# A change to a kernel

A Trainium2 kernel in Tile for eight cores. Each change is traced through the code before it is run; then its result is given, and at the end why.

## The inputs

From the reference program:

~~~python
kernel_name = 'mk_seq_postln_d1_jaxref_r4_1978d0'
~~~

The reference program's inputs, by name, type and shape, before any split over the cores:

~~~text
L0_attn_x: bfloat16 [4, 1024, 256]
L0_attn_Wq: bfloat16 [256, 256]
L0_attn_Wk: bfloat16 [256, 256]
L0_attn_Wv: bfloat16 [256, 256]
L0_attn_Wfc: bfloat16 [256, 256]
L0_ffn_router_weight: bfloat16 [32, 256]
L0_ffn_router_bias: bfloat16 [32]
L0_ffn_gate_w: bfloat16 [32, 128, 256]
L0_ffn_up_w: bfloat16 [32, 128, 256]
L0_ffn_down_w: bfloat16 [32, 256, 128]
L0_ffn_shared_gate_w: bfloat16 [256, 256]
L0_ffn_shared_up_w: bfloat16 [256, 256]
L0_ffn_shared_down_w: bfloat16 [256, 256]
~~~

## The kernel

This version passes the check below. Lines that stand in the diff are not repeated here, as marked.

~~~python
import concourse.bass as bass
from concourse import mybir
from concourse.masks import make_identity
BF = mybir.dt.bfloat16
F32 = mybir.dt.float32
F16 = mybir.dt.float16
I32 = mybir.dt.int32
AF = mybir.ActivationFunctionType
OP = mybir.AluOpType
# ... lines 10 to 29 stand in the diff
        else:
            nc.scalar.activation(out[:, j, :], h(j), AF.Identity, bias=nm[:, j:j + 1], scale=rs[:, j:j + 1])
def kernel(tc, ins, outs):
    nc = tc.nc
    out = outs[0]
    V, A, G, PE = nc.vector, nc.scalar, nc.gpsimd, nc.tensor
    x = ins["L0_attn_x"][:, :, :].rearrange("a b c -> (a b) c")
    gw = ins["L0_ffn_gate_w"][:, :, :].rearrange("e i h -> (e i) h")
    uw = ins["L0_ffn_up_w"][:, :, :].rearrange("e i h -> (e i) h")
    dw = ins["L0_ffn_down_w"][:, :, :].rearrange("e h i -> (e h) i")
    with tc.sbuf_pool(name="sb", bufs=1) as sb, tc.sbuf_pool(name="sm", bufs=1) as sm, \
            tc.tile_pool(name="dr", bufs=1, space=bass.MemoryType.DRAM) as dr, tc.sbuf_pool(name="wk", bufs=3) as wk:
        abp = tc.sbuf_pool(name="ab", bufs=1)
        ab = abp.__enter__()
        xp_ = ab.tile([128, 4, 256], BF, name="xp_")
        wq = ab.tile([128, 2, 256], BF, name="wq")
        wkk = ab.tile([128, 2, 256], BF, name="wkk")
        wv = ab.tile([128, 2, 256], BF, name="wv")
        rb1 = sm.tile([128, 32], BF, name="rb1")
        A.dma_start(out=xp_[:], in_=x.rearrange("(j p) c -> p j c", p=128))
        nc.sync.dma_start(out=wq[:], in_=ins["L0_attn_Wq"][:, :].rearrange("(b p) c -> p b c", p=128))
        A.dma_start(out=wkk[:], in_=ins["L0_attn_Wk"][:, :].rearrange("(b p) c -> p b c", p=128))
        nc.sync.dma_start(out=wv[:], in_=ins["L0_attn_Wv"][:, :].rearrange("(b p) c -> p b c", p=128))
        A.dma_start(out=rb1[:], in_=ins["L0_ffn_router_bias"][:].unsqueeze(0).to_broadcast([128, 32]))
        xT = sb.tile([128, 2, 512], BF, name="xT")
        WqkT = ab.tile([128, 2, 512], BF, name="WqkT")
        WvP = ab.tile([128, 2, 16, 2, 16], BF, name="WvP")
        WfT = ab.tile([128, 2, 256], BF, name="WfT")
        WrT = sb.tile([128, 2, 32], BF, name="WrT")
        sgT = sb.tile([128, 2, 256], BF, name="sgT")
        suT = sb.tile([128, 2, 256], BF, name="suT")
        sdT = sb.tile([128, 2, 256], BF, name="sdT")
        GT = sb.tile([128, 2, 4096], BF, name="GT")
        UT = sb.tile([128, 2, 4096], BF, name="UT")
        DT = sb.tile([128, 8192], BF, name="DT")
        tr = nc.sync.dma_start_transpose
        tr(out=WfT[:], in_=ins["L0_attn_Wfc"][:, :])
        tr(out=WrT[:], in_=ins["L0_ffn_router_weight"][:, :])
        tr(out=sgT[:], in_=ins["L0_ffn_shared_gate_w"][:, :])
        tr(out=suT[:], in_=ins["L0_ffn_shared_up_w"][:, :])
        tr(out=sdT[:], in_=ins["L0_ffn_shared_down_w"][:, :])
        for ck in range(8):
            r5 = slice(512 * ck, 512 * ck + 512)
            r10 = slice(1024 * ck, 1024 * ck + 1024)
            tr(out=GT[:, :, r5], in_=gw[r5, :])
            tr(out=UT[:, :, r5], in_=uw[r5, :])
            tr(out=DT[:, r10].unsqueeze(1), in_=dw[r10, :])
        idb = sb.tile([128, 128], BF, name="idb")
        make_identity(nc, idb[:])
        pi = sm.tile([128, 1], I32, name="pi")
        G.iota(pi[:], pattern=[[0, 1]], base=0, channel_multiplier=1)
        WfP = ab.tile([128, 2, 16, 256], BF, name="WfP")
        G.memset(WfP[:].rearrange("p a b c -> p (a b c)").bitcast(F32), 0.0)
        wz = ab.tile([128, 512], BF, name="wz")
        V.memset(wz[:], 0.0)
        mag = sm.tile([128, 4], F32, name="mag")
        V.memset(mag[:], -0.5)
        dum = sm.tile([128, 4], F32, name="dum")
        A.activation(dum[:], mag[:], AF.Exp)
        idh = sb.tile([128, 128], F16, name="idh")
        V.tensor_copy(idh[:], idb[:])
        pb = sm.tile([128, 2], I32, name="pb")
        V.tensor_single_scalar(out=pb[:, 0:1], in_=pi[:], scalar=1, op=OP.bitwise_and)
        V.tensor_single_scalar(out=pb[:, 1:2], in_=pi[:], scalar=16, op=OP.bitwise_and)
        mo = sm.tile([128, 2], F32, name="mo")
        ms = sm.tile([128, 2], F32, name="ms")
        V.tensor_copy(mo[:, 1:2], pb[:, 0:1])
        V.tensor_scalar(out=ms[:, 1:2], in0=pb[:, 1:2], scalar1=0.0625, scalar2=None, op0=OP.mult)
        V.tensor_scalar(out=mo[:, 0:1], in0=mo[:, 1:2], scalar1=-1.0, scalar2=1.0, op0=OP.mult, op1=OP.add)
        V.tensor_scalar(out=ms[:, 0:1], in0=ms[:, 1:2], scalar1=-1.0, scalar2=1.0, op0=OP.mult, op1=OP.add)
        wfd = dr.tile([256, 256], BF, name="wfd")
        G.dma_start(out=wfd[:, :].rearrange("(k p) o -> p k o", p=128), in_=WfT[:])
        for j in range(4):
            for s2 in range(2):
                G.dma_start(out=WfP[32 * j + 16 * s2:32 * j + 16 * s2 + 16, s2],
                            in_=wfd[:, :].rearrange("(h d) o -> d h o", d=16))
        ng = sm.tile([128, 32], I32, name="ng")
        G.iota(ng[:], pattern=[[1, 32]], base=0, channel_multiplier=0)
        nidx = sm.tile([128, 32], F32, name="nidx")
        G.tensor_scalar(out=nidx[:], in0=ng[:], scalar1=-1e-30, scalar2=None, op0=OP.mult)
        io32 = sm.tile([32, 32], F32, name="io32")
        G.tensor_copy(io32[:], ng[0:32, :])
        ecol = sm.tile([32, 1], F16, name="ecol")
        G.tensor_copy(ecol[:], pi[0:32, :])
        tri = sm.tile([32, 32], F16, name="tri")
# ... lines 115 to 124 stand in the diff
            def bank(shape, dt, name, b):
                return pa.tile(shape, dt, tag=name, name=name, offset=2048 * b)
# ... lines 127 to 160 stand in the diff
                        if T == 0 and o == 1:
# ... lines 162 to 410 stand in the diff
~~~

## The check

Each version is built for the chip and then run in the instruction-level simulator with its race detector on. The run must end, and the outputs must be finite and agree with the reference within bounds. A version can fail by a data race, a semaphore race, a deadlock, NaN or inf, wrong values, a read of memory that it has not written, or a refusal by the build. The simulator fills memory that was never written with NaN and refuses most reads of bytes that still belong to an earlier tile. Tile gives a tile its slot at its first write; tiles of one tag take their slots in the order in which the code first writes them, while other ready work may be reordered; a deadlock over slots is found when the kernel is built. The race detector takes semaphore waits and drains, with what follows from them, as order. Queue order serves between TensorE's matmuls and transposes, except in the row-tile case below; on another engine it does not order a compute instruction's write after an earlier compute instruction's read, whatever the distance. It also counts as data races, when nothing orders them, two engines on one PSUM bank and 32-partition quadrant, reads included; two matmuls from different row tiles of one tiling mode into one bank and quadrant; and two Pool instructions in which different Q7 cores both read or both write the same 16 partitions, the cores being counted from each operand's start partition. A wait on an engine's compute instruction covers its earlier compute instructions. Most reads of SBUF or PSUM bytes last written under another tensor's name are refused, padding included.

## Change 1, to the kernel above

~~~diff
--- before.py
+++ after.py
@@ -10,20 +10,20 @@
 AX = mybir.AxisListType
 def input_shard_spec():
     return {"L0_attn_x": (("core_a", "core_b"), "hbm", None)}
-def layernorm(nc, sm, h, out, mag, tag):
-    st = sm.tile([128, 4, 6], F32, name="st" + tag)
-    mv = sm.tile([128, 4, 2], F32, name="mv" + tag)
-    for j in range(4):
+def layernorm(nc, sm, h, out, mag, tag, nb=4):
+    st = sm.tile([128, nb, 6], F32, name="st" + tag)
+    mv = sm.tile([128, nb, 2], F32, name="mv" + tag)
+    for j in range(nb):
         nc.vector.bn_stats(out=st[:, j, :], in_=h(j))
-    for j in range(4):
+    for j in range(nb):
         nc.vector.bn_aggr(out=mv[:, j, :], in_=st[:, j, :])
-    ve = sm.tile([128, 4], F32, name="ve" + tag)
+    ve = sm.tile([128, nb], F32, name="ve" + tag)
     nc.vector.tensor_scalar(out=ve[:], in0=mv[:, :, 1], scalar1=1e-5, scalar2=None, op0=OP.add)
-    rs = sm.tile([128, 4], F32, name="rs" + tag)
-    nc.gpsimd.tensor_tensor(out=rs[:], in0=ve[:], in1=mag[:], op=OP.pow)
-    nm = sm.tile([128, 4], F32, name="nm" + tag)
+    rs = sm.tile([128, nb], F32, name="rs" + tag)
+    nc.gpsimd.tensor_tensor(out=rs[:], in0=ve[:], in1=mag[:, 0:nb], op=OP.pow)
+    nm = sm.tile([128, nb], F32, name="nm" + tag)
     nc.vector.scalar_tensor_tensor(out=nm[:], in0=mv[:, :, 0], scalar=-1.0, in1=rs[:], op0=OP.mult, op1=OP.mult)
-    for j in range(4):
+    for j in range(nb):
         if j % 2:
             nc.vector.tensor_scalar(out=out[:, j, :], in0=h(j), scalar1=mv[:, j, 0:1], scalar2=rs[:, j:j + 1],
                                     op0=OP.subtract, op1=OP.mult)
@@ -115,10 +115,18 @@
         G.memset(tri[:], 1.0)
         G.affine_select(out=tri[:], in_=tri[:], pattern=[[1, 32]], compare_op=OP.is_gt, fill=0.0, base=0,
                         channel_multiplier=-1)
+        m4 = sm.tile([32, 1], F32, name="m4")
+        G.tensor_scalar(out=m4[:], in0=pi[0:32, :], scalar1=3.5, scalar2=None, op0=OP.is_gt)
+        sel4 = sm.tile([32, 4, 128], F16, name="sel4")
+        G.memset(sel4[:].rearrange("p a b -> p (a b)"), 1.0)
+        G.affine_select(out=sel4[:], in_=sel4[:], pattern=[[-1, 4], [0, 128]], compare_op=OP.is_equal, fill=0.0, base=0,
+                        channel_multiplier=1)
         on1 = sm.tile([128, 1], F16, name="on1")
         G.memset(on1[:], 1.0)
         rb = sm.tile([128, 32], F32, name="rb")
-        G.tensor_copy(rb[:], rb1[:])
+        G.tensor_scalar(out=rb[:], in0=rb1[:], scalar1=0.5, scalar2=None, op0=OP.add)
+        gs = sm.tile([128, 4, 8], F32, name="gs")
+        G.memset(gs[:].rearrange("p j g -> p (j g)"), -1e30)
         x1h = sb.tile([128, 4, 256], F16, name="x1h")
         x1T = sb.tile([128, 2, 512], F16, name="x1T")
         with tc.psum_pool(name="pa", bufs=1) as pa:
@@ -127,34 +135,43 @@
             wm = bank([128, 512], F32, "wm", 3)
             for _ in range(6):
                 PE.matmul(wm[:], lhsT=wz[:, 0:128], rhs=wz[:], start=True, stop=True)
-            tp = [bank([128, 1024], BF, f"tp{i}", i) for i in range(3)]
-            for j in range(4):
-                for k in range(2):
-                    PE.transpose(tp[0][:, 512 * k + 128 * j:512 * k + 128 * j + 128], xp_[:, j, 128 * k:128 * k + 128],
-                                 idb[:])
-            V.tensor_copy(xT[:].rearrange("p k r -> p (k r)"), tp[0][:])
-            for w, o in ((wq, 0), (wkk, 256)):
+            ET = mybir.EngineType
+            with tc.manual_schedule(engines={ET.PE, ET.DVE, ET.Activation}):
+                tp = [bank([128, 1024], BF, f"tp{i}", i) for i in range(3)]
+                for j in range(4):
+                    for k in range(2):
+                        PE.transpose(tp[0][:, 512 * k + 128 * j:512 * k + 128 * j + 128],
+                                     xp_[:, j, 128 * k:128 * k + 128], idb[:])
+                for w, o in ((wq, 0), (wkk, 256)):
+                    for b in range(2):
+                        for k in range(2):
+                            PE.transpose(tp[1][:, 512 * k + o + 128 * b:512 * k + o + 128 * b + 128],
+                                         w[:, b, 128 * k:128 * k + 128], idb[:])
+                V.tensor_copy(xT[:].rearrange("p k r -> p (k r)"), tp[0][:])
+                A.copy(WqkT[:, 0], tp[1][:, 0:512])
+                V.tensor_copy(WqkT[:, 1], tp[1][:, 512:1024])
                 for b in range(2):
                     for k in range(2):
-                        PE.transpose(tp[1][:, 512 * k + o + 128 * b:512 * k + o + 128 * b + 128],
-                                     w[:, b, 128 * k:128 * k + 128], idb[:])
-            A.copy(WqkT[:, 0], tp[1][:, 0:512])
-            V.tensor_copy(WqkT[:, 1], tp[1][:, 512:1024])
-            for b in range(2):
-                for k in range(2):
-                    PE.transpose(tp[2][:, 256 * k + 128 * b:256 * k + 128 * b + 128], wv[:, b, 128 * k:128 * k + 128],
-                                 idb[:])
-            V.tensor_copy(WvP[:].rearrange("p k t o d -> p (k t) o d"),
-                          tp[2][:, 0:512].rearrange("p (t d) -> p t d", d=16).unsqueeze(2).to_broadcast([128, 32, 2, 16]))
-            xq = xT[:].rearrange("p k (q T) -> p k T q", T=4)
-            qk = [bank([128, 512], F32, f"qk{T}", 4 + T) for T in range(4)]
-            QKp = ab.tile([128, 4, 2, 16, 2, 16], F16, name="QKp")
-            QKT = ab.tile([128, 4, 2, 32, 16], F16, name="QKT")
-            K2 = ab.tile([128, 4, 16, 16], F16, name="K2")
-            with tc.manual_schedule(engines={mybir.EngineType.DVE}):
-                for T in range(4):
-                    for k in range(2):
-                        PE.matmul(qk[T][:], lhsT=xq[:, k, T], rhs=WqkT[:, k, :], start=(k == 0), stop=(k == 1))
+                        PE.transpose(tp[2][:, 256 * k + 128 * b:256 * k + 128 * b + 128],
+                                     wv[:, b, 128 * k:128 * k + 128], idb[:])
+                V.tensor_copy(WvP[:].rearrange("p k t o d -> p (k t) o d"),
+                              tp[2][:, 0:512].rearrange("p (t d) -> p t d", d=16).unsqueeze(2)
+                              .to_broadcast([128, 32, 2, 16]))
+                xq = xT[:].rearrange("p k (q T) -> p k T q", T=4)
+                qk = [bank([128, 512], F32, f"qk{T}", 4 + T) for T in range(4)]
+                QKp = ab.tile([128, 4, 2, 16, 2, 16], F16, name="QKp")
+                QKT = ab.tile([128, 4, 2, 32, 16], F16, name="QKT")
+                K2 = ab.tile([128, 4, 16, 16], F16, name="K2")
+                VT = ab.tile([128, 64, 2, 16], F16, name="VT")
+                V2 = ab.tile([128, 64, 32], F16, name="V2")
+                P = ab.tile([128, 2, 4, 8, 16], F16, name="P")
+                Pn = ab.tile([128, 2, 4, 8, 16], F16, name="Pn")
+                PT = ab.tile([128, 2, 4, 4, 32], F16, name="PT")
+                at = ab.tile([128, 16, 4, 4, 4], F16, name="at")
+                xc = xT[:].rearrange("p k (b c n) -> p k c b n", c=4, n=16)
+                S = [None, None]
+                rz = [None, None]
+                def evac(T):
                     for o in range(2):
                         dst = QKp[:, T, :, :, o, :].rearrange("p a h d -> p (a h) d")
                         src = qk[T][:].rearrange("p (n d) -> p n d", d=16)
@@ -162,249 +179,331 @@
                             V.tensor_scalar(out=dst, in0=src, scalar1=mo[:, o:o + 1], scalar2=None, op0=OP.mult)
                         else:
                             A.activation(dst, src, AF.Copy, scale=mo[:, o:o + 1])
-                    V.transpose(QKT[:, T].rearrange("p a i h -> p a h i"), QKp[:, T].rearrange("p a h o d -> p a h (o d)"))
-                    if T % 2 == 1:
-                        kv = QKT[:, T - 1:T + 1, 1].rearrange("p T (i o) h -> p T i o h", o=2)
-                        V.tensor_tensor(out=K2[:, T - 1:T + 1], in0=kv[:, :, :, 0], in1=kv[:, :, :, 1], op=OP.add)
-            vv = [bank([128, 4, 128], F32, f"vv{i}", i) for i in range(4)]
-            VT = ab.tile([128, 64, 2, 16], F16, name="VT")
-            V2 = ab.tile([128, 64, 32], F16, name="V2")
-            xc = xT[:].rearrange("p k (b c n) -> p k c b n", c=4, n=16)
-            for t in range(16):
+                def turn(T):
+                    V.transpose(QKT[:, T].rearrange("p a i h -> p a h i"),
+                                QKp[:, T].rearrange("p a h o d -> p a h (o d)"))
+                def pairs(T):
+                    kv = QKT[:, T:T + 2, 1].rearrange("p T (i o) h -> p T i o h", o=2)
+                    V.tensor_tensor(out=K2[:, T:T + 2], in0=kv[:, :, :, 0], in1=kv[:, :, :, 1], op=OP.add)
+                def scores(hf):
+                    S[hf] = bank([128, 4, 512], F32, f"S{hf}", 4 * hf)
+                    for Tl in range(2):
+                        T = 2 * hf + Tl
+                        for sp in range(2):
+                            for s2 in range(2):
+                                for c in range(4):
+                                    for j in range(4):
+                                        i = 16 * s2 + 4 * c + 2 * sp
+                                        pj = slice(32 * j, 32 * j + 32)
+                                        q = (Tl * 2 + sp) * 2 + s2
+                                        PE.matmul(S[hf][32 * c:32 * c + 32, j, 16 * q:16 * q + 16],
+                                                  lhsT=QKT[pj, T, 0, i:i + 2, :], rhs=K2[pj, T, i // 2, :],
+                                                  start=(q == 0), stop=False, tile_position=(32 * j, 32 * c),
+                                                  skip_group_check=True)
+                def view(hf):
+                    return S[hf][:, :, 0:128].rearrange("p j (q t) -> p j q t", t=16)
+                def rowmax(hf):
+                    m = wk.tile([128, 4, 8], F16, tag="m", name="m")
+                    V.tensor_reduce(out=m[:], in_=view(hf), axis=AX.X, op=OP.max, negate=True)
+                    for j in range(4):
+                        PE.matmul(S[hf][:, j, 0:128], lhsT=idh[:], rhs=m[:, j].unsqueeze(2).to_broadcast([128, 8, 16]),
+                                  start=False, stop=True, skip_group_check=True)
+                def rowsum(hf):
+                    z = wk.tile([128, 4, 8], F32, tag="z", name="z")
+                    V.tensor_reduce(out=z[:], in_=P[:, hf], axis=AX.X, op=OP.add)
+                    rz[hf] = wk.tile([128, 4, 8], F32, tag="rz", name="rz")
+                    V.reciprocal(rz[hf][:], z[:])
+                def norm(hf):
+                    V.tensor_tensor(out=Pn[:, hf], in0=P[:, hf],
+                                    in1=rz[hf][:].unsqueeze(3).to_broadcast([128, 4, 8, 16]), op=OP.mult)
+                    V.transpose(PT[:, hf], Pn[:, hf].rearrange("p j (q s) t -> p j q (s t)", s=2))
+                def turn_v(hf):
+                    V.transpose(V2[:].rearrange("p (b T) n -> p b T n", T=4)[:, :, 2 * hf:2 * hf + 2],
+                                VT[:].rearrange("p (b T) s t -> p b T (s t)", T=4)[:, :, 2 * hf:2 * hf + 2])
+                def attend(hf):
+                    O = bank([128, 4, 512], F32, f"O{hf}", 4 * hf)
+                    for Tl in range(2):
+                        T = 2 * hf + Tl
+                        for sp in range(2):
+                            for o in range(2):
+                                for j in range(4):
+                                    for c in range(4):
+                                        pc = slice(32 * c, 32 * c + 32)
+                                        q = (Tl * 2 + sp) * 2 + o
+                                        PE.matmul(O[32 * j:32 * j + 32, c, 16 * q:16 * q + 16],
+                                                  lhsT=V2[pc, j * 16 + sp * 8 + o * 4 + T, :],
+                                                  rhs=PT[pc, hf, j, Tl * 2 + sp, 16 * o:16 * o + 16],
+                                                  start=True, stop=True, tile_position=(32 * c, 32 * j),
+                                                  skip_group_check=True)
+                    return O
+                def keep(hf, O):
+                    for Tl in range(2):
+                        A.copy(at[:, :, :, :, 2 * hf + Tl].rearrange("p h c n -> p c n h"),
+                               O[:, :, 64 * Tl:64 * Tl + 64].rearrange("p c (n h) -> p c n h", h=16))
                 for k in range(2):
-                    for c in range(4):
-                        PE.matmul(vv[t // 4][32 * c:32 * c + 32, t % 4, :], lhsT=WvP[:, k, t].rearrange("p o d -> p (o d)"),
-                                  rhs=xc[:, k, c], start=(k == 0), stop=(k == 1), tile_position=(0, 32 * c),
-                                  skip_group_check=True)
-                if t % 4 == 3:
-                    src = vv[t // 4][:].rearrange("p t (j s n) -> p t j s n", s=2, n=16)
-                    dst = VT[:].rearrange("p (j n) s t -> p t j s n", n=16)
-                    for s2 in range(2):
-                        A.activation(dst[:, t - 3:t + 1, :, s2], src[:, :, :, s2], AF.Copy, scale=ms[:, s2:s2 + 1])
-            P = ab.tile([128, 2, 4, 8, 16], F16, name="P")
-            Pn = ab.tile([128, 2, 4, 8, 16], F16, name="Pn")
-            PT = ab.tile([128, 2, 4, 4, 32], F16, name="PT")
-            at = ab.tile([128, 16, 4, 4, 4], F16, name="at")
-            for hf in range(2):
-                S = bank([128, 4, 512], F32, f"S{hf}", 4 - 4 * hf)
-                for Tl in range(2):
-                    T = 2 * hf + Tl
-                    for sp in range(2):
+                    for T in range(4):
+                        PE.matmul(qk[T][:], lhsT=xq[:, k, T], rhs=WqkT[:, k, :], start=(k == 0), stop=(k == 1))
+                evac(0)
+                turn(0)
+                evac(1)
+                turn(1)
+                pairs(0)
+                vv = [bank([128, 4, 128], F32, f"vv{i}", i) for i in range(4)]
+                for t in range(16):
+                    for k in range(2):
+                        for c in range(4):
+                            PE.matmul(vv[t // 4][32 * c:32 * c + 32, t % 4, :],
+                                      lhsT=WvP[:, k, t].rearrange("p o d -> p (o d)"), rhs=xc[:, k, c], start=(k == 0),
+                                      stop=(k == 1), tile_position=(0, 32 * c), skip_group_check=True)
+                    if t % 4 == 3:
+                        src = vv[t // 4][:].rearrange("p t (j s n) -> p t j s n", s=2, n=16)
+                        dst = VT[:].rearrange("p (j n) s t -> p t j s n", n=16)
                         for s2 in range(2):
-                            for c in range(4):
-                                for j in range(4):
-                                    i = 16 * s2 + 4 * c + 2 * sp
-                                    pj = slice(32 * j, 32 * j + 32)
-                                    q = (Tl * 2 + sp) * 2 + s2
-                                    PE.matmul(S[32 * c:32 * c + 32, j, 16 * q:16 * q + 16],
-                                              lhsT=QKT[pj, T, 0, i:i + 2, :], rhs=K2[pj, T, i // 2, :],
-                                              start=(q == 0), stop=False, tile_position=(32 * j, 32 * c),
-                                              skip_group_check=True)
-                Sv = S[:, :, 0:128].rearrange("p j (q t) -> p j q t", t=16)
-                m = wk.tile([128, 4, 8], F16, tag="m", name="m")
-                V.tensor_reduce(out=m[:], in_=Sv, axis=AX.X, op=OP.max, negate=True)
-                for j in range(4):
-                    PE.matmul(S[:, j, 0:128], lhsT=idh[:],
-                              rhs=m[:, j].unsqueeze(2).to_broadcast([128, 8, 16]), start=False, stop=True,
-                              skip_group_check=True)
-                A.activation(P[:, hf], Sv, AF.Exp, scale=0.25)
-                z = wk.tile([128, 4, 8], F32, tag="z", name="z")
-                V.tensor_reduce(out=z[:], in_=P[:, hf], axis=AX.X, op=OP.add)
-                rz = wk.tile([128, 4, 8], F32, tag="rz", name="rz")
-                V.reciprocal(rz[:], z[:])
-                V.tensor_tensor(out=Pn[:, hf], in0=P[:, hf], in1=rz[:].unsqueeze(3).to_broadcast([128, 4, 8, 16]),
-                                op=OP.mult)
-                V.transpose(PT[:, hf], Pn[:, hf].rearrange("p j (q s) t -> p j q (s t)", s=2))
-                if hf == 0:
-                    V.transpose(V2[:], VT[:].rearrange("p b s t -> p b (s t)"))
-            A.activation(dum[:], P[:, 1, 0, 0, 0:4], AF.Silu)
-            for hf in range(2):
-                O = bank([128, 4, 512], F32, f"O{hf}", 4 - 4 * hf)
-                for Tl in range(2):
-                    T = 2 * hf + Tl
-                    for sp in range(2):
-                        for o in range(2):
-                            for j in range(4):
-                                for c in range(4):
-                                    pc = slice(32 * c, 32 * c + 32)
-                                    q = (Tl * 2 + sp) * 2 + o
-                                    PE.matmul(O[32 * j:32 * j + 32, c, 16 * q:16 * q + 16],
-                                              lhsT=V2[pc, j * 16 + sp * 8 + o * 4 + T, :],
-                                              rhs=PT[pc, hf, j, Tl * 2 + sp, 16 * o:16 * o + 16],
-                                              start=True, stop=True, tile_position=(32 * c, 32 * j),
-                                              skip_group_check=True)
-                    A.copy(at[:, :, :, :, T].rearrange("p h c n -> p c n h"),
-                           O[:, :, 64 * Tl:64 * Tl + 64].rearrange("p c (n h) -> p c n h", h=16))
-            F = [bank([128, 256], F32, f"F{j}", 4 + j) for j in range(4)]
-            for j in range(4):
-                for k in range(2):
-                    PE.matmul(F[j][:, 128 * k:128 * k + 128], lhsT=xT[:, k, 128 * j:128 * j + 128], rhs=idb[:],
-                              start=(k == 0), stop=False, skip_group_check=True)
-            av = at[:].rearrange("p h c n T -> p h (c n T)")
-            with tc.manual_schedule(engines={mybir.EngineType.PE}):
+                            A.activation(dst[:, t - 3:t + 1, :, s2], src[:, :, :, s2], AF.Copy,
+                                         scale=ms[:, s2:s2 + 1])
+                evac(2)
+                scores(0)
+                rowmax(0)
+                A.activation(P[:, 0], view(0), AF.Exp, scale=0.25)
+                evac(3)
+                turn_v(0)
+                turn(2)
+                rowsum(0)
+                norm(0)
+                turn(3)
+                pairs(2)
+                O0 = attend(0)
+                keep(0, O0)
+                scores(1)
+                turn_v(1)
+                rowmax(1)
+                A.activation(P[:, 1], view(1), AF.Exp, scale=0.25)
+                A.activation(dum[:], P[:, 1, 0, 0, 0:4], AF.Silu)
+                rowsum(1)
+                norm(1)
+                F = [bank([128, 256], F32, f"F{j}", j) for j in range(4)]
+                for j in range(4):
+                    for k in range(2):
+                        PE.matmul(F[j][:, 128 * k:128 * k + 128], lhsT=xT[:, k, 128 * j:128 * j + 128], rhs=idb[:],
+                                  start=(k == 0), stop=False, skip_group_check=True)
+                O1 = attend(1)
+                keep(1, O1)
+                av = at[:].rearrange("p h c n T -> p h (c n T)")
                 for h in range(16):
                     for s2 in range(2):
                         for j in range(4):
                             pj = slice(32 * j, 32 * j + 32)
                             PE.matmul(F[j][64 * s2:64 * s2 + 64, :], lhsT=av[pj, h, :], rhs=WfP[pj, s2, h, :],
-                                      start=False, stop=(h == 15), tile_position=(32 * j, 64 * s2), skip_group_check=True)
+                                      start=False, stop=(h == 15), tile_position=(32 * j, 64 * s2),
+                                      skip_group_check=True)
             layernorm(nc, sm, lambda j: F[j][:], x1h, mag, "a")
             abp.__exit__(None, None, None)
             mop = tc.sbuf_pool(name="mo", bufs=1, reuse_waits="tile")
             mo_ = mop.__enter__()
-            y = bank([128, 4, 256], F32, "y", 4)
-            xp = bank([128, 2, 512], F16, "xp", 0)
-            for j in range(4):
+            y = [bank([128, 2, 256], F32, f"y{h}", 4 + h) for h in range(2)]
+            xp = [bank([128, 512], F16, f"xp{k}", 6 + k) for k in range(2)]
+            for k in range(2):
+                for j in range(4):
+                    PE.transpose(xp[k][:, 128 * j:128 * j + 128], x1h[:, j, 128 * k:128 * k + 128], idh[:])
+            A.copy(x1T[:, 0], xp[0][:])
+            V.tensor_copy(x1T[:, 1], xp[1][:])
+            L = bank([128, 4, 32], F32, "L", 0)
+            with tc.high_priority():
                 for k in range(2):
-                    PE.transpose(xp[:, k, 128 * j:128 * j + 128], x1h[:, j, 128 * k:128 * k + 128], idh[:])
-            A.copy(x1T[:, 0], xp[:, 0])
-            V.tensor_copy(x1T[:, 1], xp[:, 1])
-            L = bank([128, 4, 32], F32, "L", 1)
-            for j in range(4):
-                for k in range(2):
-                    PE.matmul(L[:, j, :], lhsT=x1T[:, k, 128 * j:128 * j + 128], rhs=WrT[:, k, :], start=(k == 0),
-                              stop=(k == 1), skip_group_check=True)
-            th = sm.tile([128, 4, 32], F32, name="th")
-            A.activation(th[:], L[:], AF.Tanh, scale=0.5)
-            for j in range(4):
-                PE.matmul(y[:, j, :], lhsT=idh[:], rhs=x1h[:, j, :], start=(j % 2 == 0), stop=False,
-                          skip_group_check=True)
-            def glu(n, gl, ul, d=""):
+                    for j in range(4):
+                        PE.matmul(L[:, j, :], lhsT=x1T[:, k, 128 * j:128 * j + 128], rhs=WrT[:, k, :],
+                                  start=(k == 0 and j == 0), stop=(k == 1), skip_group_check=True)
+                th = sm.tile([128, 4, 32], F32, name="th")
+                A.activation(th[:], L[:], AF.Tanh, scale=0.5)
+            def gate_up(n, gl, ul, mul, sl, hd):
                 g = bank([128, 512], F32, f"g{n}", 2 + n % 2)
                 u = bank([128, 512], F32, f"u{n}", 6 + n % 2)
                 for k in range(2):
                     PE.matmul(g[:], lhsT=gl(k), rhs=x1T[:, k], start=(k == 0), stop=(k == 1))
                 for k in range(2):
                     PE.matmul(u[:], lhsT=ul(k), rhs=x1T[:, k], start=(k == 0), stop=(k == 1))
-                sl = wk.tile([128, 512], F16, tag="sl" + d, name="sl")
                 A.activation(sl[:], g[:], AF.Silu)
-                hd = wk.tile([128, 512], F16, tag="hd" + d, name="hd")
-                V.tensor_tensor(out=hd[:], in0=sl[:], in1=u[:], op=OP.mult)
-                return hd
-            def down(hw, rhs, last=False):
-                for j in range(4):
-                    PE.matmul(y[:, j, :], lhsT=hw[:, 128 * j:128 * j + 128], rhs=rhs, start=False,
-                              stop=last, skip_group_check=True)
-            sh = []
-            for n in range(2):
-                cs = slice(128 * n, 128 * n + 128)
-                sh.append(glu(n, lambda k: sgT[:, k, cs], lambda k: suT[:, k, cs]))
-            for n in range(2):
-                down(sh[n], sdT[:, n, :])
-            sg = sm.tile([128, 4, 32], F32, name="sg")
-            V.tensor_scalar(out=sg[:], in0=th[:], scalar1=0.5, scalar2=0.5, op0=OP.mult, op1=OP.add)
-            sf = sm.tile([128, 4, 4, 8], F32, name="sf")
-            sff = sf[:].rearrange("p j g e -> p j (g e)")
-            V.tensor_tensor(out=sff, in0=sg[:], in1=rb[:].unsqueeze(1).to_broadcast([128, 4, 32]), op=OP.add)
-            g8 = sm.tile([128, 4, 4, 8], F32, name="g8")
-            for j in range(4):
-                for g in range(4):
-                    V.max(out=g8[:, j, g, :], in_=sf[:, j, g, :])
-            gs = sm.tile([128, 4, 4], F32, name="gs")
-            V.tensor_tensor(out=gs[:], in0=g8[:, :, :, 0], in1=g8[:, :, :, 1], op=OP.add)
-            lo = sm.tile([128, 4, 2], F32, name="lo")
-            hi = sm.tile([128, 4, 2], F32, name="hi")
-            V.tensor_tensor(out=lo[:], in0=gs[:, :, 0:2], in1=gs[:, :, 2:4], op=OP.min)
-            V.tensor_tensor(out=hi[:], in0=gs[:, :, 0:2], in1=gs[:, :, 2:4], op=OP.max)
-            t1 = sm.tile([128, 4], F32, name="t1")
-            t2 = sm.tile([128, 4], F32, name="t2")
-            V.tensor_tensor(out=t1[:], in0=lo[:, :, 0], in1=lo[:, :, 1], op=OP.max)
-            V.tensor_tensor(out=t2[:], in0=hi[:, :, 0], in1=hi[:, :, 1], op=OP.min)
-            V.tensor_tensor(out=t1[:], in0=t1[:], in1=t2[:], op=OP.max)
-            gm = sm.tile([128, 4, 4], F32, name="gm")
-            V.tensor_tensor(out=gm[:], in0=gs[:], in1=t1[:].unsqueeze(2).to_broadcast([128, 4, 4]), op=OP.is_ge)
-            tm = sm.tile([128, 4, 4, 8], F32, name="tm")
-            tmf = tm[:].rearrange("p j g e -> p j (g e)")
-            V.tensor_tensor(out=tm[:], in0=sf[:], in1=gm[:].unsqueeze(3).to_broadcast([128, 4, 4, 8]), op=OP.mult)
-            V.tensor_tensor(out=tmf, in0=tmf, in1=nidx[:].unsqueeze(1).to_broadcast([128, 4, 32]), op=OP.add)
-            m8 = sm.tile([128, 4, 8], F32, name="m8")
-            for j in range(4):
-                V.max(out=m8[:, j, :], in_=tmf[:, j, :])
-            sel = sm.tile([128, 4, 32], F16, name="sel")
-            V.tensor_tensor(out=sel[:], in0=tmf, in1=m8[:, :, 3:4].to_broadcast([128, 4, 32]), op=OP.is_ge)
-            cl = bank([32, 64], F32, "cl", 1)
-            for j in range(4):
-                PE.matmul(cl[:, 0:1], lhsT=sel[:, j, :], rhs=on1[:], start=(j == 0), stop=(j == 3),
-                          skip_group_check=True)
-            act = sm.tile([32, 1], F16, name="act")
-            V.tensor_scalar(out=act[:], in0=cl[:, 0:1], scalar1=0.5, scalar2=None, op0=OP.is_gt)
-            actf = sm.tile([32, 1], F32, name="actf")
-            V.tensor_scalar(out=actf[:], in0=cl[:, 0:1], scalar1=0.5, scalar2=None, op0=OP.is_gt)
-            PE.matmul(cl[:, 2:3], lhsT=tri[:], rhs=act[:], start=True, stop=True, skip_group_check=True)
-            pos = sm.tile([32, 1], F32, name="pos")
-            V.tensor_copy(pos[:], cl[:, 2:3])
-            oh = sm.tile([32, 33], F16, name="oh")
-            V.tensor_scalar(out=oh[:, 0:32], in0=io32[:], scalar1=pos[:, 0:1], scalar2=actf[:, 0:1], op0=OP.is_equal,
-                            op1=OP.mult)
-            PE.matmul(cl[0:1, 4:36], lhsT=ecol[:], rhs=oh[:, 0:32], start=True, stop=True, skip_group_check=True)
-            PE.matmul(cl[0:1, 36:37], lhsT=act[:], rhs=on1[0:32, :], start=True, stop=True, skip_group_check=True)
-            lst = sm.tile([1, 33], I32, name="lst")
-            V.tensor_copy(lst[:], cl[0:1, 4:37])
-            w = sm.tile([128, 4, 32], F32, name="w")
-            V.tensor_tensor(out=w[:], in0=sel[:], in1=sg[:], op=OP.mult)
-            ws = sm.tile([128, 4], F32, name="ws")
-            V.tensor_reduce(out=ws[:], in_=w[:], axis=AX.X, op=OP.add)
-            V.tensor_scalar(out=ws[:], in0=ws[:], scalar1=1e-20, scalar2=0.4, op0=OP.add, op1=OP.mult)
-            V.reciprocal(ws[:], ws[:])
-            w16 = sm.tile([128, 4, 32], F16, name="w16")
-            V.tensor_tensor(out=w16[:], in0=w[:], in1=ws[:].unsqueeze(2).to_broadcast([128, 4, 32]), op=OP.mult)
-            wp = bank([32, 512], F16, "wp", 0)
-            for j in range(4):
-                PE.transpose(wp[:, 128 * j:128 * j + 128], w16[:, j, :], idh[:])
-            wT = sb.tile([32, 512], F16, name="wT")
-            V.tensor_copy(wT[:], wp[:])
-            wl = bank([32, 512], F32, "wl", 0)
-            PE.matmul(wl[:], lhsT=oh[:, 0:32], rhs=wT[:], start=True, stop=True)
-            wls = sb.tile([32, 512], F16, name="wls")
-            V.tensor_copy(wls[:], wl[:])
-            wld = dr.tile([32, 512], F16, name="wld")
-            nc.sync.dma_start(out=wld[:, :], in_=wls[:])
-            wbs = mo_.tile([128, 28, 512], F16, name="wbs")
-            for c in range(7):
-                nc.sync.dma_start(out=wbs[:, 4 * c:4 * c + 4, :],
-                                  in_=wld[4 * c + 4:4 * c + 8, :].unsqueeze(0).to_broadcast([128, 4, 512]))
-            cnt = nc.values_load(lst[0:1, 32:33], min_val=0, max_val=32)
+                if mul is V:
+                    V.tensor_tensor(out=hd[:], in0=sl[:], in1=u[:], op=OP.mult)
+                else:
+                    uc = wk.tile([128, 512], F16, tag="uc", name="uc")
+                    A.copy(uc[:], u[:])
+                    G.tensor_tensor(out=hd[:], in0=sl[:], in1=uc[:], op=OP.mult)
+            def down(hw, rhs, halves=(0, 1), last=False):
+                for h in halves:
+                    for j in range(2):
+                        c0 = 128 * (2 * h + j if len(halves) == 2 else j)
+                        PE.matmul(y[h][:, j, :], lhsT=hw[:, c0:c0 + 128], rhs=rhs, start=False, stop=last,
+                                  skip_group_check=True)
             GTv = GT[:].rearrange("p k (e i) -> p k e i", i=128)
             UTv = UT[:].rearrange("p k (e i) -> p k e i", i=128)
             DTv = DT[:].rearrange("p (e h) -> p e h", h=256)
-            def expert(i, d):
-                ev = PE.value_load(lst[0:1, i:i + 1], min_val=0, max_val=31)
-                e = bass.ds(ev, 1)
-                hd = glu(i, lambda k: GTv[:, k, e, :], lambda k: UTv[:, k, e, :], d)
+            early = []
+            for n in range(2):
+                cs = slice(128 * n, 128 * n + 128)
+                sl = wk.tile([128, 512], F16, tag="sl", name="sl")
+                hd = sm.tile([128, 512], F16, name=f"hs{n}")
+                gate_up(n, lambda k: sgT[:, k, cs], lambda k: suT[:, k, cs], G, sl, hd)
+                early.append(hd)
+            for h in range(2):
+                for j in range(2):
+                    PE.matmul(y[h][:, j, :], lhsT=idh[:], rhs=x1h[:, 2 * h + j, :], start=(j == 0), stop=False,
+                              skip_group_check=True)
+            first = []
+            for n in range(4):
+                sl = wk.tile([128, 512], F16, tag="sl", name="sl")
+                hd = sm.tile([128, 512], F16, name=f"hf{n}")
+                gate_up(2 + n, lambda k: GTv[:, k, n, :], lambda k: UTv[:, k, n, :], G, sl, hd)
+                first.append(hd)
+                if n < 2:
+                    down(early[n], sdT[:, n, :])
+            with tc.high_priority():
+                sf = sm.tile([128, 4, 4, 8], F32, name="sf")
+                sff = sf[:].rearrange("p j g e -> p j (g e)")
+                V.scalar_tensor_tensor(out=sff, in0=th[:], scalar=0.5,
+                                       in1=rb[:].unsqueeze(1).to_broadcast([128, 4, 32]), op0=OP.mult, op1=OP.add)
+                g8 = sm.tile([128, 4, 4, 8], F32, name="g8")
+                for j in range(4):
+                    for g in range(4):
+                        V.max(out=g8[:, j, g, :], in_=sf[:, j, g, :])
+                V.tensor_tensor(out=gs[:, :, 0:4], in0=g8[:, :, :, 0], in1=g8[:, :, :, 1], op=OP.add)
+                gt = sm.tile([128, 4, 8], F32, name="gt")
+                for j in range(4):
+                    V.max(out=gt[:, j, :], in_=gs[:, j, :])
+                gm = sm.tile([128, 4, 4], F32, name="gm")
+                V.tensor_tensor(out=gm[:], in0=gs[:, :, 0:4], in1=gt[:, :, 1:2].to_broadcast([128, 4, 4]), op=OP.is_ge)
+                tm = sm.tile([128, 4, 4, 8], F32, name="tm")
+                tmf = tm[:].rearrange("p j g e -> p j (g e)")
+                V.tensor_tensor(out=tm[:], in0=sf[:], in1=gm[:].unsqueeze(3).to_broadcast([128, 4, 4, 8]), op=OP.mult)
+                V.tensor_tensor(out=tmf, in0=tmf, in1=nidx[:].unsqueeze(1).to_broadcast([128, 4, 32]), op=OP.add)
+                m8 = sm.tile([128, 4, 8], F32, name="m8")
+                for j in range(4):
+                    V.max(out=m8[:, j, :], in_=tmf[:, j, :])
+                sel = sm.tile([128, 4, 32], F16, name="sel")
+                V.tensor_tensor(out=sel[:], in0=tmf, in1=m8[:, :, 3:4].to_broadcast([128, 4, 32]), op=OP.is_ge)
+                cl = bank([32, 64], F32, "cl", 1)
+                for j in range(4):
+                    PE.matmul(cl[:, 0:1], lhsT=sel[:, j, :], rhs=on1[:], start=(j == 0), stop=(j == 3),
+                              skip_group_check=True)
+                act = sm.tile([32, 1], F16, name="act")
+                V.tensor_scalar(out=act[:], in0=cl[:, 0:1], scalar1=0.5, scalar2=m4[:, 0:1], op0=OP.is_gt, op1=OP.mult)
+                actf = sm.tile([32, 1], F32, name="actf")
+                V.tensor_scalar(out=actf[:], in0=cl[:, 0:1], scalar1=0.5, scalar2=m4[:, 0:1], op0=OP.is_gt, op1=OP.mult)
+                PE.matmul(cl[:, 2:3], lhsT=tri[:], rhs=act[:], start=True, stop=True, skip_group_check=True)
+                pos = sm.tile([32, 1], F32, name="pos")
+                V.tensor_copy(pos[:], cl[:, 2:3])
+                oh = sm.tile([32, 32], F16, name="oh")
+                V.tensor_scalar(out=oh[:], in0=io32[:], scalar1=pos[:, 0:1], scalar2=actf[:, 0:1], op0=OP.is_equal,
+                                op1=OP.mult)
+                PE.matmul(cl[0:1, 4:36], lhsT=ecol[:], rhs=oh[:], start=True, stop=True, skip_group_check=True)
+                PE.matmul(cl[0:1, 36:37], lhsT=act[:], rhs=on1[0:32, :], start=True, stop=True, skip_group_check=True)
+                lst = sm.tile([1, 33], I32, name="lst")
+                V.tensor_copy(lst[:], cl[0:1, 4:37])
+                sg = sm.tile([128, 4, 32], F32, name="sg")
+                G.tensor_scalar(out=sg[:], in0=th[:], scalar1=0.5, scalar2=0.5, op0=OP.mult, op1=OP.add)
+                w = sm.tile([128, 4, 32], F32, name="w")
+                V.tensor_tensor(out=w[:], in0=sel[:], in1=sg[:], op=OP.mult)
+                ws = sm.tile([128, 4], F32, name="ws")
+                V.tensor_reduce(out=ws[:], in_=w[:], axis=AX.X, op=OP.add)
+                V.tensor_scalar(out=ws[:], in0=ws[:], scalar1=1e-20, scalar2=0.4, op0=OP.add, op1=OP.mult)
+                V.reciprocal(ws[:], ws[:])
+                w16 = sm.tile([128, 4, 32], F16, name="w16")
+                V.tensor_tensor(out=w16[:], in0=w[:], in1=ws[:].unsqueeze(2).to_broadcast([128, 4, 32]), op=OP.mult)
+                wp = bank([32, 512], F16, "wp", 0)
+                for j in range(4):
+                    PE.transpose(wp[:, 128 * j:128 * j + 128], w16[:, j, :], idh[:])
+                wT = sb.tile([32, 512], F16, name="wT")
+                V.tensor_copy(wT[:], wp[:])
+                wl = bank([32, 512], F32, "wl", 0)
+                PE.matmul(wl[:], lhsT=oh[:], rhs=wT[:], start=True, stop=True)
+                wls = sb.tile([32, 512], F16, name="wls")
+                V.tensor_copy(wls[:], wl[:])
+            wld = dr.tile([32, 512], F16, name="wld")
+            nc.sync.dma_start(out=wld[:, :], in_=wls[:])
+            NS = 14
+            wbs = mo_.tile([128, 28, 512], F16, name="wbs")
+            for a, b in ((17, 20), (0, 4), (4, 8), (8, 12), (12, 14), (20, 24), (24, 28)):
+                nc.sync.dma_start(out=wbs[:, a:b, :],
+                                  in_=wld[a:b, :].unsqueeze(0).to_broadcast([128, b - a, 512]))
+            tc.no_sync_barrier()
+            cnt = nc.values_load(lst[0:1, 32:33], min_val=0, max_val=28)
+            def slot(i):
+                ev = nc.values_load(lst[0:1, i:i + 1], engines=(ET.PE,), min_val=0, max_val=31,
+                                    skip_runtime_bounds_check_because="the list holds expert numbers")
+                return bass.ds(ev, 1)
+            def weight(hd, lhsT, n, tag):
+                wb = bank([128, 512], F32, f"wb{n}", n % 2)
+                PE.matmul(wb[:], lhsT=lhsT, rhs=wT[:], start=True, stop=True)
+                hw = sm.tile([128, 512], F16, name=tag)
+                V.tensor_tensor(out=hw[:], in0=hd[:], in1=wb[:], op=OP.mult)
+                return hw
+            fw = [weight(first[n], sel4[:, n, :], n, f"fw{n}") for n in range(4)]
+            def full(i, d):
+                e = slot(i)
+                sl = wk.tile([128, 512], F16, tag="sl" + d, name="sl")
+                hd = wk.tile([128, 512], F16, tag="hd" + d, name="hd")
+                gate_up(6 + i, lambda k: GTv[:, k, e, :], lambda k: UTv[:, k, e, :], V, sl, hd)
+                if i < 17:
+                    wb = bank([128, 512], F32, f"wbd{i}", i % 2)
+                    PE.matmul(wb[:], lhsT=oh[:, i:i + 1].to_broadcast([32, 128]), rhs=wT[:], start=True, stop=True)
+                    src = wb[:]
+                else:
+                    src = wbs[:, i, :]
                 hw = wk.tile([128, 512], F16, tag="hw" + d, name="hw")
-                if i < 4:
-                    wb = bank([128, 512], F32, f"wb{i}", i % 2)
-                    PE.matmul(wb[:], lhsT=oh[:, i:i + 1].to_broadcast([32, 128]), rhs=wT[:], start=True, stop=True)
-                    V.tensor_tensor(out=hw[:], in0=hd[:], in1=wb[:], op=OP.mult)
-                else:
-                    V.tensor_tensor(out=hw[:], in0=hd[:], in1=wbs[:, i - 4, :], op=OP.mult)
+                V.tensor_tensor(out=hw[:], in0=hd[:], in1=src, op=OP.mult)
                 return hw, DTv[:, e, :]
-            def run(i0, i1, prev):
-                for i in range(i0, i1):
-                    cur = expert(i, str(max(0, i0 - 12) // 4))
+            fill = [[0, 1], [2], [3], []]
+            for n, (a, b) in enumerate(((14, 17), (17, 20), (20, 24), (24, 28))):
+                with tc.If(cnt > a) as cmp:
+                    prev = None
+                    for i in range(a, b):
+                        cur = full(i, str(n))
+                        if prev is not None:
+                            down(*prev)
+                        prev = cur
+                    for f in fill[n]:
+                        down(fw[f], DTv[:, f, :])
+                    down(*prev)
+                if fill[n]:
+                    with cmp.Else():
+                        for f in fill[n]:
+                            down(fw[f], DTv[:, f, :])
+            ob = [mo_.tile([128, 2, 256], BF, name=f"ob{h}") for h in range(2)]
+            every = [mo_.tile([128, 8, 512], BF, name=f"every{h}") for h in range(2)]
+            of = out[:, :, :].rearrange("a b c -> (a b) c").rearrange("(r j p) c -> j p r c", p=128, j=4)
+            for h in range(2):
+                hs = slice(256 * h, 256 * h + 256)
+                prev = None
+                for q in range(NS // 2):
+                    n = 2 * q + h * NS
+                    es = [slot(2 * q + z) for z in range(2)]
+                    g = bank([128, 2, 256], F32, f"gh{h}{q}", 2 + q % 2)
+                    u = bank([128, 2, 256], F32, f"uh{h}{q}", 6 + q % 2)
+                    for dst, W in ((g, GTv), (u, UTv)):
+                        for z in range(2):
+                            for k in range(2):
+                                PE.matmul(dst[:, z, :], lhsT=W[:, k, es[z], :], rhs=x1T[:, k, hs], start=(k == 0),
+                                          stop=(k == 1), skip_group_check=True)
+                    sl = wk.tile([128, 2, 256], F16, tag="sl", name="sl")
+                    A.activation(sl[:], g[:], AF.Silu)
+                    hd = wk.tile([128, 2, 256], F16, tag="hd", name="hd")
+                    V.tensor_tensor(out=hd[:], in0=sl[:], in1=u[:], op=OP.mult)
+                    hw = wk.tile([128, 2, 256], F16, tag="hw", name="hw")
+                    V.tensor_tensor(out=hw[:], in0=hd[:], in1=wbs[:, 2 * q:2 * q + 2, hs], op=OP.mult)
                     if prev is not None:
-                        down(*prev)
-                    prev = cur
-                if i1 == 32:
-                    down(*prev)
-                    return
-                with tc.If(cnt > i1) as cmp:
-                    run(i1, i1 + 4, prev)
-                with cmp.Else():
-                    down(*prev)
-            run(0, 16, None)
-            ob = sb.tile([128, 4, 256], BF, name="ob")
-            layernorm(nc, sm, lambda j: y[:, j, :], ob, mag, "b")
-        tc.no_sync_barrier()
-        every = mo_.tile([128, 8, 1024], BF, name="every")
-        with tc.collective(replica_groups=[list(range(8))], shared_outs=[every[:]], sems=1) as cc:
-            (recv,) = cc.sems
-            cc.remote_dma_broadcast_einops(every[:], ob[:].rearrange("p j c -> p (j c)"), remote_sem=recv,
-                                           repeat="R p f -> S p R f")
-            cc.wait_inc(recv, 16, acquire=[every[:]])
-        of = out[:, :, :].rearrange("a b c -> (a b) c").rearrange("(r p) c -> p r c", p=128)
-        ev = every[:].rearrange("p r (j c) -> p (r j) c", j=4)
-        for n in range(4):
-            eng = nc.sync if n % 2 == 0 else nc.scalar
-            eng.dma_start(out=of[:, 8 * n:8 * n + 8], in_=ev[:, 8 * n:8 * n + 8])
+                        for z in range(2):
+                            down(prev[0][:, z, :], DTv[:, prev[1][z], :], halves=(h,))
+                    prev = (hw, es)
+                for z in range(2):
+                    down(prev[0][:, z, :], DTv[:, prev[1][z], :], halves=(h,), last=True)
+                layernorm(nc, sm, lambda j: y[h][:, j, :], ob[h], mag, f"b{h}", 2)
+                with tc.collective(replica_groups=[list(range(8))], shared_outs=[every[h][:]], sems=1) as cc:
+                    (recv,) = cc.sems
+                    cc.remote_dma_broadcast_einops(every[h][:], ob[h][:].rearrange("p j c -> p (j c)"), remote_sem=recv,
+                                                   repeat="R p f -> S p R f")
+                    cc.wait_inc(recv, 16, acquire=[every[h][:]])
+                ev = every[h][:].rearrange("p r (j c) -> p j r c", j=2)
+                for j in range(2):
+                    eng = nc.scalar if h == 1 and j == 1 else nc.sync
+                    eng.dma_start(out=of[2 * h + j], in_=ev[:, j])
         mop.__exit__(None, None, None)
~~~

### Trace

1. The hunks in order.
 - `layernorm` gains `nb` (tile widths and `mag[:, 0:nb]`).
 - New SBUF tiles `m4`, `sel4` and `gs`; `rb` becomes bias plus 0.5.
 - The attention part moves under `manual_schedule` of PE, DVE and Activation. Scores, exp and attend are reordered, S/O go to `4*hf`, and F goes to banks 0-3.
 - `y` splits into banks 4 and 5, and `xp` into banks 6 and 7. `L` is in bank 0 with loop order k, j.
 - Experts 0-3 are computed statically. The list holds experts above 3; slots 14-27 sit in four flat Ifs, and slots 0-13 run last in two row halves.
 - There are two collectives and new output DMAs, and `no_sync_barrier` moves earlier.

2. PSUM occupancy in the attention part, in written order. `tp` takes banks 0-2, `wm` 3, `qk` 4-7.
 - `vv` takes 0-3: every `tp` copy stands earlier, and `wm` has no reader.
 - `S0` takes 0-3: all four `vv` evacuations precede `scores(0)`.
 - `O0` takes 0-3 after `A.activation(P[:, 0], view(0), ...)`.
 - `S1` takes 4-7: `evac(2)` and `evac(3)` stand before `scores(1)`.
 - `F` takes 0-3 after `keep(0, O0)`, and `O1` takes 4-7 after the second Exp.

 Could the fixed order of three engines form a cycle? Every producer and every release stands earlier in the text than its user, so written order is itself a legal order. No cycle appears.

3. Row tiles. In `scores` the position is `(32*j, 32*c)` and the output is `S[hf][32*c.., j, ...]`. Index j steps 512 fp32, one bank, so row tile j owns its bank. In `attend`, row tile 32c writes bank c. In the F loop, row tile 32j writes `F[j]`. In these loops no two row tiles meet in a bank and quadrant.

4. Accumulation bits. `scores` starts only at q=0 per bank and quadrant. For q=1..7 the bits are clear, so those writes overwrite; by the Trainium skill's PSUM page a later matmul without the first flag then adds where bits are set, so the max matmul adds over columns 0-127. F: k=0 clears the bank and writes 0:128, k=1 overwrites 128:256, and `attend(1)` in between uses other banks. No fault there.

5. Are attention operands ready?
 - `pairs(0)` reads QKT T=0,1 after `turn(0)` and `turn(1)`; `pairs(2)` follows `turn(2)` and `turn(3)`, before `scores(1)`.
 - `turn_v(0)` fills T=0,1 of V2. `attend(0)` indexes `j*16+sp*8+o*4+T`, whose remainder mod 4 is T, thus 0 or 1. `turn_v(1)` comes before `attend(1)`.
 - `keep(0)` writes planes 0,1 of `at` and `keep(1)` planes 2,3, all before `av` is read.

 Each is written first.

6. `L`: only `k == 0 and j == 0` starts. With k outside, a start per j at k=0 would also be harmless, but a single one certainly is: j=1..3 overwrite clear bits and k=1 adds. `y[h]` is [128,2,256] fp32, exactly 2048 bytes; j=0 clears, j=1 overwrites, and all later `down` calls use `start=False`. Both seeds are written before any `down`. The seeds issue from one queue and touch one bank, which Tile tracks at bank level.

7. Routing. `gs` is filled with -1e30 and columns 0-3 are overwritten; `V.max` over 8 values sorts, and `gt[:, :, 1:2]` is the second largest of the four groups, the same threshold as the old min/max network. `sf` is 0.5·th + (bias + 0.5), equal up to rounding; only a near tie could flip. The nidx tie-break is unchanged. `m4` is 1 for partitions 4-31, so `act`, `actf`, `pos` and `oh` cover experts 4-31: at most 28, matching `max_val=28`.

8. Static experts. `sel4` keeps 1 where p - n = 0, so `sel4[:, n, :]` transposed times `wT` broadcasts the weight row of expert n. `fill` is [0,1], [2], [3], []; every f is added once whether its If or its Else runs.

9. Slots. First trip: `cnt > 14` runs 14, 15, 16 from `wbd`. Then 17-19, 20-23 and 24-27 read `wbs[:, i]`. The loads are 17-20, 0-4, 4-8, 8-12, 12-14, 20-24 and 24-28. Rows 14-16 of `wbs` stay unwritten; does anything read them? `if i < 17` takes `wb` instead, and the final loop reads `wbs[:, 2 * q:2 * q + 2, hs]` with q up to 6, so rows 12 and 13 at most. Slots past `cnt` have a zero column in `oh`, hence weight zero, and expert number 0: a valid finite product.

10. Final loop. q=0: `gh00` bank 2, `uh00` bank 6; q=1: 3 and 7; q=6: 2 and 6. z=0 finishes both k before z=1's start clears the bank. `down(..., halves=(h,))` has c0=128·j over a 256-wide `hw`. For h=0, DVE and ACT read bank 4 while PE works on banks 2, 3, 6, 7 and 5. `hw` holds current and previous in three buffers. No bank is shared without a Tile dependency.

11. Engine legality. Pool never touches PSUM: `A.copy(uc[:], u[:])` moves u first, and the other Pool operands, `th`, `pi` and `rb1` among them, are SBUF. Its new operands start at partition 0, so Q7 cores match. `tensor_scalar` on `cl` mixes an immediate with an fp32 pointer `m4`. Two-input DVE operations start at partition 0 too. `is_equal` in `affine_select` is new; the Trainium skill does not say that it is barred.

12. Space. `sb` is about 60 KiB, `sm` near 17, `wk` 16 tags × 3 × 1 KiB plus small ones, near 50, and `ab` about 62; `mo_` is about 46 and reuses `ab`. The sum is near 190 KiB against about 208, a wide margin.

13. Collectives. `every[h]` and `ob[h]` are distinct tiles per h, and each collective opens its own semaphore list with `sems=1`. Could the second broadcast meet the first wait? Nothing printed shows shared counters, but their allocation is not visible. Neither collective stands in an If, so all eight cores reach both. Output: row r·512 + (2h+j)·128 + p maps to `every[h][p, r, j·256 + c]`, which agrees with `of[2 * h + j]`.

14. Weighing. No certain fault was found. The riskiest new access is the DVE/ACT read of `y[0]` while PE still accumulates the other half; `y = [bank([128, 2, 256], F32, f"y{h}", 4 + h) ...` closes it by giving each half its own bank. Residual risks are the second collective's semaphore and a builder check. The forecast is a pass.

Verdict before the run: it passes the check (chance of passing: 75 in 100).

### Result

The version passed the check.

## Why change 1 passed

A near version deadlocked:

~~~text
concourse.bass_interp.DeadlockException: Deadlock detected!
Tile S0_427 (needed by I-428, InstMatmult from kernel.py::199) is waiting for a slot of tag 'S0' (without tag= or offset=, a tile's tag is its name) of pool 'pa' (bufs=1); live tiles on the bytes of that tag's free slots: qk3_260.
If tiles on the same bytes must be live at the same time, give one of them other bytes, for example with offset= or a larger ring window.
Core 0, ins I-429, InstMatmult from kernel.py::199 deadlocked waiting for instruction I-428, InstMatmult from kernel.py::199 to start in instruction I-429
[cut]
~~~

From that version to this one:

~~~diff
--- before.py
+++ after.py
@@ -187,5 +187,5 @@
                     V.tensor_tensor(out=K2[:, T:T + 2], in0=kv[:, :, :, 0], in1=kv[:, :, :, 1], op=OP.add)
                 def scores(hf):
-                    S[hf] = bank([128, 4, 512], F32, f"S{hf}", 4 - 4 * hf)
+                    S[hf] = bank([128, 4, 512], F32, f"S{hf}", 4 * hf)
                     for Tl in range(2):
                         T = 2 * hf + Tl
@@ -222,5 +222,5 @@
                                 VT[:].rearrange("p (b T) s t -> p b T (s t)", T=4)[:, :, 2 * hf:2 * hf + 2])
                 def attend(hf):
-                    O = bank([128, 4, 512], F32, f"O{hf}", 4 - 4 * hf)
+                    O = bank([128, 4, 512], F32, f"O{hf}", 4 * hf)
                     for Tl in range(2):
                         T = 2 * hf + Tl
@@ -282,5 +282,5 @@
                 rowsum(1)
                 norm(1)
-                F = [bank([128, 256], F32, f"F{j}", 4 + j) for j in range(4)]
+                F = [bank([128, 256], F32, f"F{j}", j) for j in range(4)]
                 for j in range(4):
                     for k in range(2):
@@ -302,5 +302,5 @@
             mo_ = mop.__enter__()
             y = [bank([128, 2, 256], F32, f"y{h}", 4 + h) for h in range(2)]
-            xp = [bank([128, 512], F16, f"xp{k}", k) for k in range(2)]
+            xp = [bank([128, 512], F16, f"xp{k}", 6 + k) for k in range(2)]
             for k in range(2):
                 for j in range(4):
@@ -308,5 +308,5 @@
             A.copy(x1T[:, 0], xp[0][:])
             V.tensor_copy(x1T[:, 1], xp[1][:])
-            L = bank([128, 4, 32], F32, "L", 2)
+            L = bank([128, 4, 32], F32, "L", 0)
             with tc.high_priority():
                 for k in range(2):
~~~

The easiest break is the slot of `S0`. Inside `manual_schedule` of PE, DVE and Activation the written order is fixed, and `scores(0)`, `rowmax(0)` and the first Exp stand before `evac(3)`. Only `evac(3)` reads `qk3`, which `bank(..., f"qk{T}", 4 + T)` puts in bank 7.

The passing line is `f"S{hf}", 4 * hf`, so `S0` takes banks 0-3. Those belonged to `vv`, whose four evacuations all stand before `scores(0)`. `S1` takes banks 4-7 only after `evac(3)`.

The near version had `4 - 4 * hf`, which put `S0` on banks 4-7. Its message says `S0_427`, needed by the matmul I-428, waits while `qk3_260` is live. The release needs `evac(3)`, which runs on Activation alone, since `if T == 0 and o == 1:` sends only one half of `evac(0)` to DVE. On Activation it stands behind `A.activation(P[:, 0], view(0), ...)`, which reads `S0`. That closes the cycle. The message names the tile and the holder; the return path is read from the code. The deciding rule, a slot freed only when its live tile is released, comes from the message.

The other swapped banks follow: `O0` after the first Exp, `F` on 0-3 after `keep(0, O0)`, `O1` after the second Exp, `xp` on 6-7 and `L` on bank 0.

On a chip. No chip run of this version is shown, and a pass in the simulator leaves that open.

The trace in hindsight. Step 2 decided it: it places `S0` on 0-3 after the `vv` evacuations and finds every release earlier in the text than its user. It did not say that `evac(3)` after `scores(0)` makes the choice of banks essential, and step 14 names `y[0]` as riskiest instead.

Step 6 is false in "a start per j at k=0 would also be harmless". With k outside, the starts at j=1, 2 and 3 would clear the bank's bits, so k=1 would overwrite the k=0 partial sums of j=0, 1 and 2 (not run). `start=(k == 0 and j == 0)` is needed.

The result settles, for the simulator, step 13's doubt about the second collective and step 11's about `is_equal`.

To carry over. When PSUM banks are reassigned under a manual schedule, check for each new tile that the last reader of every earlier tile on its banks stands before the new tile's first write, and not behind a reader of the new tile on the same engine.
